# A change to a kernel

A Trainium2 kernel in raw Bass. Each change is traced through the code before it is run; then its result is given, and at the end why.

## The kernel

This version passes the check below. Parts that the changes do not touch are left out, as marked.

~~~python
import concourse.bass as bass
from concourse import mybir
from contextlib import ExitStack
def gnn_moe_layer_kernel(
    nc: bass.Bass,
    x: bass.AP,
    src: bass.AP,
    dst: bass.AP,
    edge_weight: bass.AP,
    gnn_W: bass.AP,
    gnn_bias: bass.AP,
    gamma: bass.AP,
# ... lines 13 to 18 left out
    b2: bass.AP,
    h_table: bass.AP,
    edge_list: bass.AP,
    out: bass.AP,
):
    fp32 = mybir.dt.float32
    fp16 = mybir.dt.float16
    bf16 = mybir.dt.bfloat16
    i32 = mybir.dt.int32
# ... lines 28 to 30 left out
    AX = mybir.AxisListType
    ds = bass.ds
    P = 128
    N, D = x.shape
    E = src.shape[0]
    NE, _, HID = W1.shape
    KD = D // P
    KH = HID // P
    NT = -(-N // P)
    PAD = NT * P - N
    EPS = 1e-5
    WSCALE = 64.0
    GC = 4
    NG = 4
    TC = GC * NG
    COLS = E // P
    LEFT = E - COLS * P
# ... lines 48 to 54 stand in the diff
    QC = 4
    QROWS = QC * P
    MAXQ = E // QROWS + 1 + NT
    SLOTS = 32
# ... lines 59 to 61 left out
    assert BLK == SLOTS and -(-MAXQ // RQ) + 1 <= edge_list.shape[0] // (BLK * P)
    assert QROWS == 512 and RQ == 8 and GQ == 2
    SB = 4
    NSB = (NT - 2) // SB
    assert NT == 2 + SB * NSB and NSB % 2 == 0
    NHC = NE * KH
    YPS = SB * NE + SB
    assert YPS % 3 == 0
    ctx = ExitStack()
    with ctx:
        ctx.enter_context(nc.allow_non_contiguous_dma(reason="small constants, one element per row"))
        def sb(name, shape, dt):
            return ctx.enter_context(nc.sbuf_tensor(name, shape, dt))
        def sem(name):
            return ctx.enter_context(nc.semaphore(name))
        chosen = sb("chosen", [P, GC, NB], fp32)
        w_high = sb("w_high", [P, CH], fp16)
        pos_f = sb("pos_f", [P, TC], fp32)
        pos_i = sb("pos_i", [P, TC], i32)
# ... lines 81 to 88 stand in the diff
        nch_f = sb("nch_f", [P, NB], fp32)
        ones_f = sb("ones_f", [P, P], fp32)
        start_f = sb("start_f", [P, NB + 1], fp32)
        start_i = sb("start_i", [P, NB + 1], i32)
        some_i = sb("some_i", [P, NB + 1], i32)
        gstart_i = sb("gstart_i", [P, NB + 1], i32)
        gahead_i = sb("gahead_i", [P, NB], i32)
        run_row = sb("run_row", [1, 1, NB], fp32)
        blocks_f = sb("blocks_f", [P, 1], fp32)
        blocks_i = sb("blocks_i", [P, 1], i32)
        blocks_n = sb("blocks_n", [P, 1], i32)
        ident = sb("ident", [P, P], fp32)
        iota_i = sb("iota_i", [P, P], i32)
        iota_h = sb("iota_h", [P, P], fp16)
        iota_b = sb("iota_b", [P, NB], bf16)
        ones_b = sb("ones_b", [P, P], bf16)
        before_b = sb("before_b", [P, P], bf16)
        zero_h = sb("zero_h", [1, 512], fp16)
        one_h = sb("one_h", [1, P], fp16)
        bias_f = sb("bias_f", [1, D], fp32)
        bias_hl = sb("bias_hl", [1, 2 * D], fp16)
# ... lines 110 to 114 left out
        b2_t = sb("b2_t", [P, SB, D], fp32)
        w_t = sb("w_t", [P, KD, D], fp32)
        w1h = sb("w1h", [P, NE, KD, HID], fp16)
# ... lines 118 to 132 left out
        row_id = [sb(f"row_id{j}", [P, SEG], i32) for j in range(BLK // SEG)]
        stage = sb("stage", [P, SLOTS * 2 * D], fp16)
        room = sb("room", [P, 4 * CH], fp32)
        acc = sb("acc", [P, 2, SB, D], fp32)
        xT = [sb(f"xT{i}", [P, KD, P], fp32) for i in range(2)]
        xTh = sb("xTh", [P, 2, KD, SB * P], fp16)
        xTl = sb("xTl", [P, 2, KD, SB * P], fp16)
        h32 = sb("h32", [P, 4, 512], fp32)
        hh = sb("hh", [P, 2, KH, 512], fp16)
        hl = sb("hl", [P, 2, KH, 512], fp16)
# ... lines 143 to 155 left out
        target = room[:, 0:SLOTS * P].bitcast(fp16)
        dst_i = room[:, 0:CH].bitcast(i32)
        wgt = room[:, CH:2 * CH]
        bucket = room[:, 2 * CH:3 * CH]
        row_in_tile = room[:, 3 * CH:4 * CH]
        src_i = h32[:, :, :].rearrange("p a b -> p (a b)")[:, 0:CH].bitcast(i32)
# ... lines 162 to 167 stand in the diff
        psA, psH, psY, psT, psM = bank[0], bank[2:4], [bank[4], bank[5], bank[1]], bank[6], bank[7]
        ps_count, ps_run = bank[2], bank[0:2]
        s_pad = sem("s_pad")
        s_edges = sem("s_edges")
        s_small = sem("s_small")
        s_b2z = sem("s_b2z")
        s_const = sem("s_const")
        s_constv = sem("s_constv")
# ... lines 176 to 186 stand in the diff
        s_ranks = sem("s_ranks")
        s_read = sem("s_read")
# ... lines 189 to 195 stand in the diff
        s_ln = sem("s_ln")
        s_own = sem("s_own")
        s_lntr = sem("s_lntr")
        s_lnt = sem("s_lnt")
# ... lines 200 to 233 left out
        def reached(eng, s, value, gate=True):
            if isinstance(value, int):
                if value > 0:
                    eng.wait_ge(s, value)
                return
            eng.wait_ge(s, value)
            if gate:
                eng.sem_inc(s_gate, 1)
        clear_v = edge_list.rearrange("(p a) c -> p (a c)", p=P)
        NCLR = clear_v.shape[1] // zeros_rec.shape[1]
        assert NCLR * zeros_rec.shape[1] == clear_v.shape[1]
# ... lines 245 to 248 left out
        @block.sync
        def _(sp):
            sp.wait_ge(s_pad, 3)
            for t, a in ((src_i, src), (dst_i, dst), (wgt, edge_weight)):
# ... lines 253 to 258 stand in the diff
                sp.dma_start(bet[:, k:k + 1], beta[k * P:(k + 1) * P].rearrange("(p c) -> p c", c=1)).then_inc(s_small, 16)
                sp.dma_start(wr_t[:, k, :], Wr[k * P:(k + 1) * P, :]).then_inc(s_small, 16)
                sp.dma_start(w_t[:, k, :], gnn_W[k * P:(k + 1) * P, :]).then_inc(s_small, 16)
            for e in range(NE):
                for m in range(KH):
                    sp.dma_start(b1_t[:, e * KH + m:e * KH + m + 1],
                                 b1[e, m * P:(m + 1) * P].rearrange("(p c) -> p c", c=1)).then_inc(s_small, 16)
            for q in range(SB):
                sp.dma_start(b2_t[32 * q:32 * q + NE, q, :], b2[:, :]).then_inc(s_small, 16)
            sp.dma_start(br_t[:, :], br.rearrange("(a n) -> a n", a=1)).then_inc(s_small, 16)
            sp.dma_start(bias_f[:, :], gnn_bias.rearrange("(a n) -> a n", a=1)).then_inc(s_small, 16)
            for n in range(2 * NE):
                e, second = n // 2, n % 2
                if n >= NWS:
                    sp.wait_ge(s_wlo, n - NWS + 1)
                w = (W2[e].rearrange("(k p) n -> p k n", p=P) if second
# ... lines 275 to 284 stand in the diff
            reached(sp, s_hhl, 1)
            sp.dma_start(h_table[0:P - PAD, :], hrow_hl[PAD:P, :]).then_inc(s_hst, 16)
            with sp.Fori(2, NT) as b:
                reached(sp, s_ln, b)
                sp.dma_start(xt[0][:, :], x[ds(b * P - PAD, P), :]).then_inc(s_xload, 16)
                reached(sp, s_hhl, b)
                sp.dma_start(h_table[ds((b - 1) * P - PAD, P), :], hrow_hl[:, :]).then_inc(s_hst, 16)
            reached(sp, s_hhl, NT)
# ... lines 293 to 300 stand in the diff
                             list_v[ds(b, 1), :, :].rearrange("b p n -> p (b n)")).then_inc(s_recl, 16)
            def relay(b):
                reached(sp, s_tgt, (b - 2) * RG)
                load_block(b + 1)
                reached(sp, s_recl, 16 * (b + 2))
                for k in range(SLOTS):
                    reached(sp, s_gat[k], 16 * (b + 1), gate=False)
                    if k % QC == QC - 1:
                        sp.sem_inc(s_gath, 1)
            load_block(0)
            sp.wait_ge(s_recl, 16)
            for b in range(3):
                relay(b)
            with sp.Fori(3, blocks) as b:
                relay(b)
        @block.gpsimd
        def _(pool):
            nc.gpsimd.memset(ident[:, :], 0.0).then_inc(s_const, 1)
            nc.gpsimd.memset(before_b[:, :], 1.0).then_inc(s_const, 1)
            nc.gpsimd.iota(iota_i[:, :], pattern=[[1, P]], base=0, channel_multiplier=0).then_inc(s_const, 1)
            pool.wait_ge(s_const, 3)
            nc.gpsimd.affine_select(out=ident[:, :], in_=ident[:, :], compare_op=ALU.not_equal, fill=1.0,
                                    base=0, pattern=[[-1, P]], channel_multiplier=1).then_inc(s_const, 1)
            nc.gpsimd.affine_select(out=before_b[:, :], in_=before_b[:, :], compare_op=ALU.is_gt, fill=0.0,
                                    base=0, pattern=[[1, P]], channel_multiplier=-1).then_inc(s_const, 1)
            for n in range(2 * NE):
                e, second = n // 2, n % 2
                hi = (w2h if second else w1h)[:, e, :, :].rearrange("p k n -> p (k n)")
# ... lines 329 to 349 stand in the diff
                reached(pool, s_gath, (b - 1) * RQ + (j + 1) * SEG // QC)
                first = ((b % RECB) * BLK + j * SEG) * 4
                nc.gpsimd.tensor_copy(row_id[j][:, :], rec[:, ds(first, SEG * 4)].rearrange(
                    "p (r c) -> p r c", c=4)[:, :, 0]).then_inc(s_ids, 1)
            def gather(b):
                reached(pool, s_recl, 16 * (b + 1))
                ids(b, 0)
                for j in range(BLK // SEG):
# ... lines 358 to 360 left out
                    for k in range(j * SEG, (j + 1) * SEG):
                        if k % QC == 0:
                            reached(pool, s_summed, b * RQ + k // QC + 1)
                        pool.indirect_dma_start(
                            out=stage[:, k * 2 * D:(k + 1) * 2 * D], out_offset=None, in_=h_table[:, :],
                            in_offset=bass.IndirectOffsetOnAxis(ap=row_id[j][:, k % SEG:k % SEG + 1], axis=0),
                        ).then_inc(s_gat[k], 16)
            gather(0)
            with pool.Fori(1, blocks) as b:
                gather(b)
        @block.scalar
        def _(act):
            for n in range(2 * NE):
# ... lines 374 to 391 stand in the diff
                        nc.scalar.activation(lnt[:, :, :].rearrange("p k n -> p (k n)"), psT[:, 0:KD * P],
                                             ACT.Copy).then_inc(s_lnt, 1)
                    if tile and g == 3:
                        reached(act, s_hmm, i + 1)
                        reached(act, s_hst, 16 * i)
# ... lines 397 to 407 stand in the diff
                act.dma_start(xt[par][:, :], x[ds(b * P - PAD, P), :]).then_inc(s_xl[par], 16)
            def transposed(b, par, spar, q):
                reached(act, s_tr, b + 1)
                reached(act, s_lgm, b - 1)
                reached(act, s_xTl, b - 1)
                for k in range(KD):
                    nc.scalar.activation(xT[par][:, k, :], psT[:, k * P:(k + 1) * P], ACT.Identity,
                                         scale=gam[:, k:k + 1], bias=bet[:, k:k + 1])
                for k in range(KD):
                    last = nc.scalar.activation(xTh[:, spar, k, q * P:(q + 1) * P], psT[:, k * P:(k + 1) * P],
                                                ACT.Identity, scale=gam[:, k:k + 1], bias=bet[:, k:k + 1])
                last.then_inc(s_xTh, 1)
            def gelus(f, e):
# ... lines 421 to 423 left out
                for m in range(KH):
                    reached(act, s_w1, n0 + m + 1)
                    reached(act, s_hl, n0 + m - 3)
                    nc.scalar.activation(h32[:, m, :], psH[m % 2][:, :], ACT.Gelu,
                                         scale=1.0 / WSCALE, bias=b1_t[:, e * KH + m:e * KH + m + 1])
                    nc.scalar.activation(hh[:, e % 2, m, :], psH[m % 2][:, :], ACT.Gelu,
                                         scale=1.0 / WSCALE,
# ... lines 431 to 434 left out
            def weights_T(f):
                reached(act, s_wtr, f + 1)
                nc.scalar.activation(wT[:, :], psM[:, P:2 * P], ACT.Copy).then_inc(s_wT, 1)
# ... lines 438 to 451 left out
            def store(f, fpar):
                reached(act, s_yadd, (f + 1) * YPS)
                if isinstance(f, int) and f == 0:
                    act.dma_start(out[0:P - PAD, :], acc[PAD:P, 0, 0, :]).then_inc(s_ost, 16)
                    act.dma_start(out[P - PAD:2 * P - PAD, :], acc[:, 0, 1, :]).then_inc(s_ost, 16)
# ... lines 457 to 460 left out
            act.wait_ge(s_hrow, NT)
            act.dma_start(xt[0][PAD:P, :], x[0:P - PAD, :]).then_inc(s_xl[0], 16)
            act.dma_start(xt[1][:, :], x[P - PAD:2 * P - PAD, :]).then_inc(s_xl[1], 16)
# ... lines 464 to 467 left out
            def pair(j, last):
                for h in range(2):
                    s, f = 2 * j + 1 + h, 2 * j + h
                    for q in range(SB):
                        b = 2 + (2 * j + h) * SB + q
                        more = not (last and h == 1 and q == SB - 1)
# ... lines 474 to 476 left out
            with act.Fori(1, NSB // 2 - 1) as j:
# ... lines 478 to 484 left out
        def _(dve):
            nc.vector.memset(src_i[:, COLS:CH], N).then_inc(s_pad, 1)
            nc.vector.memset(dst_i[:, COLS:CH], 0).then_inc(s_pad, 1)
            nc.vector.memset(wgt[:, COLS:CH], 0.0).then_inc(s_pad, 1)
# ... lines 489 to 497 stand in the diff
            nc.vector.memset(one_h[:, :], 1.0)
            nc.vector.memset(start_f[:, 0:1], 0.0)
            nc.vector.memset(acc[:, 0, :, :].rearrange("p q d -> p (q d)"), 0.0)
# ... lines 501 to 503 left out
            nc.vector.memset(ix[:, :, :].rearrange("p q n -> p (q n)"), 0)
            nc.vector.memset(wfull[:, :, :].rearrange("p q n -> p (q n)"), 0.0)
            dve.wait_ge(s_const, 3)
# ... lines 507 to 512 stand in the diff
            def then(ins):
                own[0] += 1
                ins.then_inc(s_prep, 1)
                dve.wait_ge(s_prep, own[0])
            dve.wait_ge(s_edges, 16 * 6)
            then(nc.vector.tensor_scalar(src_i[:, :], src_i[:, :], PAD, None, ALU.add))
            row_bits, bucket_bits = row_in_tile[:, :].bitcast(i32), bucket[:, :].bitcast(i32)
            then(nc.vector.tensor_scalar(row_bits, src_i[:, :], P - 1, None, ALU.bitwise_and))
# ... lines 521 to 547 stand in the diff
            then(nc.vector.tensor_tensor_scan(start_f[:, 1:NB + 1], ones_f[:, 0:NB], nch_f[:, :], 0.0,
                                              ALU.mult, ALU.add))
            then(nc.vector.tensor_copy(start_i[:, :], start_f[:, :]))
            then(nc.vector.tensor_scalar(run_row[0:1, 0, :], start_f[0:1, 0:NB], float(QROWS), None, ALU.mult))
            then(nc.vector.tensor_scalar(blocks_i[:, :], start_f[:, NT:NT + 1], float(RQ - 1), None, ALU.add))
            then(nc.vector.tensor_scalar(blocks_n[:, :], blocks_i[:, :], 3, None, ALU.logical_shift_right))
            then(nc.vector.tensor_scalar(some_i[:, :], start_f[:, :], float(GQ - 1), None, ALU.add))
            then(nc.vector.tensor_scalar(gstart_i[:, :], some_i[:, :], 1, None, ALU.logical_shift_right))
            then(nc.vector.tensor_scalar(some_i[:, :], start_f[:, :], float(RQ), None, ALU.add))
            then(nc.vector.tensor_scalar(some_i[:, :], some_i[:, :], 1, None, ALU.logical_shift_right))
            then(nc.vector.tensor_tensor(gahead_i[:, :], some_i[:, 0:NB], gstart_i[:, 1:NB + 1], ALU.min))
            dve.sem_inc(s_tables, 1)
            def normalise(out_ap, in_ap, s, base, twice=False):
# ... lines 561 to 563 left out
                reached(dve, s, base + 2, gate=False)
                if twice:
                    nc.vector.tensor_scalar(ve[:, :], mv[:, 1:2], 1.0 + EPS, EPS * EPS, ALU.mult, ALU.add).then_inc(s, 1)
                else:
                    nc.vector.tensor_scalar(ve[:, :], mv[:, 1:2], EPS, None, ALU.add).then_inc(s, 1)
                reached(dve, s, base + 3, gate=False)
                nc.vector.tensor_scalar(rs[:, :].bitcast(i32), ve[:, :].bitcast(i32), -0.5, float(0x5F3759DF),
                                        ALU.mult, ALU.add).then_inc(s, 1)
                nc.vector.tensor_scalar(vh[:, :], ve[:, :], -0.5, None, ALU.mult).then_inc(s, 1)
                for k in range(3):
                    reached(dve, s, base + 5 + 2 * k, gate=False)
                    nc.vector.scalar_tensor_tensor(rq[:, :], rs[:, :], rs[:, 0:1], vh[:, :], ALU.mult,
                                                   ALU.mult).then_inc(s, 1)
                    reached(dve, s, base + 6 + 2 * k, gate=False)
                    nc.vector.scalar_tensor_tensor(rs[:, :], rq[:, :], 1.5, rs[:, :], ALU.add,
# ... lines 579 to 584 stand in the diff
                nc.vector.tensor_copy(run_row[0:1, 0, :],
                                      ps_run[g % 2][0:1, GC * NB:(GC + 1) * NB]).then_inc(s_run, 1)
                for c in range(GC):
                    last = nc.vector.scalar_tensor_tensor(
                        chosen[:, c, :], ps_run[g % 2][:, c * NB:(c + 1) * NB], 1.0, onehot[:, g, c, :], ALU.mult, ALU.mult,
                        accum_out=pos_f[:, g * GC + c:g * GC + c + 1])
                last.then_inc(s_read, 1)
            def split_row(n):
# ... lines 593 to 605 stand in the diff
                        reached(dve, s_lntr, i)
                        normalise(zb[0][:, :], xt[0][:, :], s_own, OWN * i).then_inc(s_ln, 1)
                reached(dve, s_read, (i + 1) * NG, gate=False)
                nc.vector.tensor_copy(pos_i[:, :], pos_f[:, :]).then_inc(s_pos, 1)
                reached(dve, s_pos, 5 * i + 1, gate=False)
                nc.vector.tensor_scalar(pos_a[:, :], pos_i[:, :], -BLK * P, None, ALU.bitwise_and).then_inc(s_pos, 1)
                nc.vector.tensor_scalar(pos_b[:, :], pos_i[:, :], P - 1, 5, ALU.bitwise_and,
                                        ALU.logical_shift_left).then_inc(s_pos, 1)
                nc.vector.tensor_scalar(pos_c[:, :], pos_i[:, :], 7, BLK - 1, ALU.logical_shift_right,
                                        ALU.bitwise_and).then_inc(s_pos, 1)
                reached(dve, s_pos, 5 * i + 4, gate=False)
# ... lines 617 to 631 stand in the diff
                at = (g % RG) * (GQ * QC * 2 * P)
                field = (g % (RECB * RG)) * (GQ * QC * 4)
                for c in range(GQ * QC):
                    for part in range(2):
                        last = nc.vector.tensor_scalar(
                            target[:, ds(at + (2 * c + part) * P, P)], iota_h[:, :],
                            rec[:, ds(field + 4 * c + 1, 1)], rec[:, ds(field + 4 * c + 2 + part, 1)],
                            ALU.is_equal, ALU.mult)
                last.then_inc(s_tgt, 1)
            def table(t, b, biggest):
                return dve.value_load(t[0:1, ds(b, 1)], min_val=0, max_val=biggest)
            def ahead(b, k):
                first, end = table(gstart_i, b, MAXQ), table(gahead_i, b, MAXQ)
                with dve.If(first + k < end):
                    if k < 2:
                        target_rows(first + k)
                    else:
                        with dve.Fori(first + k, end) as g:
                            target_rows(g)
            def rest(b):
                first, end = table(gahead_i, b, MAXQ), table(gstart_i, b + 1, MAXQ)
                with dve.If(first < end):
                    with dve.Fori(first, end) as g:
                        target_rows(g)
            def epilogue(b, par, spar, q, loads, s):
                rows = acc[:, spar, q, :]
                reached(dve, s_agg, b + 1, gate=False)
                reached(dve, s_xl[par], 16 * loads, gate=False)
                if not isinstance(s, int) or s > 1:
                    reached(dve, s_ost, 16 * s, gate=False)
                nc.vector.tensor_tensor(rows, xt[par][:, :], psA[:, 0:D], ALU.add).then_inc(s_own3, 1)
                reached(dve, s_own3, OWN3 * b + 1, gate=False)
                nc.vector.tensor_tensor(rows, rows, psA[:, D:2 * D], ALU.add).then_inc(s_x1, 1)
                reached(dve, s_x1, b + 1, gate=False)
                reached(dve, s_tr, b - 1, gate=False)
                normalise(zb[par][:, :], rows, s_own3, OWN3 * b + 1, twice=True).then_inc(s_z, 1)
            def x_low(b, par, spar, q):
                reached(dve, s_xTh, b + 1, gate=False)
                nc.vector.tensor_tensor(xTl[:, spar, :, q * P:(q + 1) * P], xT[par][:, :, :],
                                        xTh[:, spar, :, q * P:(q + 1) * P], ALU.subtract).then_inc(s_xTl, 1)
# ... lines 672 to 678 left out
            def finalise(s):
                base = 8 * s
                reached(dve, s_top, 2 * (SB * s + 2), gate=False)
                nc.vector.tensor_tensor(diff[:, :], mx[:, :, 1], mx[:, :, 0], ALU.subtract).then_inc(s_diff, 1)
                nc.vector.tensor_copy(ixf[:, :, :], ix[:, :, 0:2]).then_inc(s_fin, 1)
                reached(dve, s_exp, s + 1, gate=False)
                nc.vector.tensor_scalar(den[:, :], ex[:, :], 1.0, WSCALE, ALU.add, ALU.mult).then_inc(s_fin, 1)
# ... lines 686 to 688 left out
                nc.vector.tensor_tensor(tw[:, :, 1], ex[:, :], tw[:, :, 0], ALU.mult).then_inc(s_fin, 1)
                for k, eq in enumerate((eq0, eq1)):
                    nc.vector.tensor_tensor(eq[:, :, :], iota8[:, :, :], ixf[:, :, k:k + 1].to_broadcast([P, SB, NE]),
                                            ALU.is_equal).then_inc(s_fin, 1)
                reached(dve, s_fin, base + 6, gate=False)
                for k, eq in enumerate((eq0, eq1)):
                    nc.vector.tensor_tensor(eq[:, :, :], eq[:, :, :], tw[:, :, k:k + 1].to_broadcast([P, SB, NE]),
                                            ALU.mult).then_inc(s_fin, 1)
                reached(dve, s_fin, base + 8, gate=False)
                reached(dve, s_wtr, s, gate=False)
                nc.vector.tensor_tensor(wfull[:, :, 0:NE], eq0[:, :, :], eq1[:, :, :], ALU.add).then_inc(s_wf, 1)
            def h_low(f, e):
                for m in range(KH):
                    reached(dve, s_hh, f * NHC + e * KH + m + 1, gate=False)
                    nc.vector.tensor_tensor(hl[:, e % 2, m, :], h32[:, m, :], hh[:, e % 2, m, :],
                                            ALU.subtract).then_inc(s_hl, 1)
            def add_b2(f, fpar):
                reached(dve, s_wf, f + 1, gate=False)
                for q in range(SB):
                    reached(dve, s_y, f * YPS + q + 1, gate=False)
                    nc.vector.tensor_tensor(acc[:, fpar, q, :], acc[:, fpar, q, :], psY[q % 3][:, 0:D],
                                            ALU.add).then_inc(s_yadd, 1)
            def add_expert(f, fpar, e):
                for q in range(SB):
# ... lines 713 to 715 left out
                    nc.vector.scalar_tensor_tensor(acc[:, fpar, q, :], psY[(SB + e * SB + q) % 3][:, 0:D], wfull[:, q, e:e + 1],
                                                   acc[:, fpar, q, :], ALU.mult, ALU.add).then_inc(s_yadd, 1)
            def step(s, q, f, spar, b, loads, more=True):
# ... lines 719 to 739 left out
                if b is not None:
                    top2(b, q)
                if f is not None and q == SB - 1:
                    add_expert(f, 1 - spar, 2 * q + 1)
# ... lines 744 to 749 stand in the diff
            for q in range(2):
                step(0, q, None, 0, q, 1)
            def pair(j, last):
                for h in range(2):
                    for q in range(SB):
                        b = 2 + (2 * j + h) * SB + q
                        step(2 * j + 1 + h, q, 2 * j + h, 1 - h, b, 2 + 4 * j + 2 * h + q // 2,
                             not (last and h == 1 and q == SB - 1))
            pair(0, False)
            with dve.Fori(1, NSB // 2 - 1) as j:
                pair(j, False)
            pair(NSB // 2 - 1, True)
            for q in range(SB):
                step(None, q, NSB, 1, None, None, False)
        @block.tensor
        def _(pe):
# ... lines 766 to 788 stand in the diff
                    copies = ps[:, 0:(GC + 1) * NB].rearrange("p (c b) -> p c b", b=NB)
                    nc.tensor.matmul(copies, ones_f[0:1, 0:P], run_row[0:1, :, :].to_broadcast([1, GC + 1, NB]),
                                     start=True, stop=False)
                    for c in range(GC):
                        n = GC - c
                        nc.tensor.matmul(copies[:, c + 1:, :], ones_b[:, :],
                                         onehot[:, g, c:c + 1, :].to_broadcast([P, n, NB]), start=False, stop=False)
                    nc.tensor.matmul(ps[:, 0:NG_B], before_b[:, :], flat[g], start=False,
                                     stop=True).then_inc(s_ranks, 1)
                    if tile and g == 1:
                        reached(pe, s_ln, i + 1)
                        reached(pe, s_lnt, i)
                        for k in range(KD):
                            last = nc.tensor.transpose(psT[:, k * P:(k + 1) * P], zb[0][:, k * P:(k + 1) * P], ident[:, :])
                        last.then_inc(s_lntr, 1)
                    if tile and g == 2:
                        reached(pe, s_lnt, i + 1)
                        reached(pe, s_hrow, i)
                        for k in range(KD):
                            last = nc.tensor.matmul(psM[:, 0:D], lnt[:, k, :], w_t[:, k, :], start=(k == 0),
# ... lines 809 to 814 stand in the diff
            with pe.Fori(NT, TURNS) as i:
                turn(i, False)
            pe.wait_ge(s_bias, 3)
            pe.wait_ge(s_wlo, 2 * NE)
            pe.wait_ge(s_hrow, NT)
            pe.wait_ge(s_read, TURNS * NG)
            pe.sem_inc(s_summed, RQ)
            def chunks(b):
                reached(pe, s_x1, b)
                nc.tensor.matmul(psA[:, :], one_h[:, :], bias_hl[:, :], start=True, stop=False)
                lo_t = pe.value_load(start_i[0:1, ds(b, 1)], min_val=0, max_val=MAXQ)
                hi_t = pe.value_load(start_i[0:1, ds(b + 1, 1)], min_val=1, max_val=MAXQ)
                with pe.Fori(lo_t, hi_t) as t:
                    reached(pe, s_tgt, t // GQ + 1)
                    at, rows = (t % RQ) * (QC * 2 * P), (t % RQ) * (QC * 2 * D)
                    for c in range(QC):
                        nc.tensor.matmul(psA[:, :], target[:, ds(at + 2 * c * P, P)],
                                         stage[:, ds(rows + 2 * c * D, 2 * D)], start=False, stop=False)
                        last = nc.tensor.matmul(psA[:, 0:D], target[:, ds(at + (2 * c + 1) * P, P)],
                                                stage[:, ds(rows + 2 * c * D, D)], start=False, stop=False)
                    last.then_inc(s_summed, 1)
                nc.tensor.matmul(psA[:, :], zero_h[:, 0:P], zero_h[:, :], start=False,
                                 stop=True).then_inc(s_agg, 1)
            def transposes(b, par):
                reached(pe, s_z, b + 1)
                reached(pe, s_xTh, b)
                for k in range(KD):
                    last = nc.tensor.transpose(psT[:, k * P:(k + 1) * P], zb[par][:, k * P:(k + 1) * P], ident[:, :])
                last.then_inc(s_tr, 1)
            def logits(b, par):
# ... lines 845 to 847 left out
                for k in range(KD):
                    last = nc.tensor.matmul(psM[:, 0:NE], xT[par][:, k, :], wr_t[:, k, :], start=False,
                                            stop=(k == KD - 1))
                last.then_inc(s_lgm, 1)
            def hidden(f, fpar, e):
                for m in range(KH):
                    reached(pe, s_hh, f * NHC + e * KH + m - 1)
                    col = slice(m * P, (m + 1) * P)
                    for k in range(KD):
                        wh, wl = w1h[:, e, k, col], w1l[:, e, k, col]
                        xh, xl = xTh[:, fpar, k, :], xTl[:, fpar, k, :]
                        for n, (a, c) in enumerate(((wh, xh), (wh, xl), (wl, xh))):
                            last = nc.tensor.matmul(psH[m % 2][:, :], a, c, start=(k == 0 and n == 0),
                                                    stop=(k == KD - 1 and n == 2))
                    last.then_inc(s_w1, 1)
            def expert(f, e):
                reached(pe, s_hl, f * NHC + (e + 1) * KH)
                for q in range(SB):
                    reached(pe, s_yadd, f * YPS + SB + e * SB + q - 2)
                    rows = slice(q * P, (q + 1) * P)
                    for m in range(KH):
                        ah, al = hh[:, e % 2, m, rows], hl[:, e % 2, m, rows]
                        for n, (a, c) in enumerate(((ah, w2h), (ah, w2l), (al, w2h))):
                            last = nc.tensor.matmul(psY[(SB + e * SB + q) % 3][:, 0:D], a, c[:, e, m, :], start=(m == 0 and n == 0),
                                                    stop=(m == KH - 1 and n == 2))
                    last.then_inc(s_y, 1)
# ... lines 874 to 916 left out
def kernel(**inputs):
# ... lines 918 to 930 left out
    edge_list = nc.dram_tensor("edge_list", (66 * 4096, 4), f32).ap()
# ... lines 932 to 935 left out
~~~

## The check

Each version is built for the chip and then run in the instruction-level simulator with its race detector on. The run must end, and the outputs must be finite and agree with the reference within bounds. A version can fail by a data race, a semaphore race, a deadlock, NaN or inf, wrong values, a read of memory that it has not written, or a refusal by the build. The simulator fills memory that was never written with NaN and refuses most reads of bytes that still belong to an earlier tile.

## Change 1, to the kernel above

~~~diff
--- before.py
+++ after.py
@@ -48,7 +48,7 @@
     TURNS = -(-(COLS + (LEFT > 0)) // TC)
     CH = TURNS * TC
     NB = NT + 2
-    assert NB * GC <= 512 and NT < TURNS and PAD > 0
+    assert NB * GC <= 512 and NT < TURNS - 2 and NT % 2 == TURNS % 2 == 0 and PAD > 0
     BLK = 32
     SEG = 8
     RECB = 4
@@ -81,8 +81,11 @@
         pos_a = sb("pos_a", [P, TC], i32)
         pos_b = sb("pos_b", [P, TC], i32)
         pos_c = sb("pos_c", [P, TC], i32)
-        list_row = [sb(f"list_row{g}", [P, GC], i32) for g in range(NG)]
-        record = [sb(f"record{g}", [P, GC, 4], fp32) for g in range(NG)]
+        list_row = [[sb(f"list_row{t}_{g}", [P, GC], i32) for g in range(NG)] for t in range(2)]
+        record = [[sb(f"record{t}_{g}", [P, GC, 4], fp32) for g in range(NG)] for t in range(2)]
+        bucket_h = sb("bucket_h", [P, CH], fp16)
+        bucket_no = sb("bucket_no", [P, NB], fp32)
+        cnt_part = sb("cnt_part", [P, NB], fp32)
         cnt_f = sb("cnt_f", [P, NB], fp32)
         cnt_i = sb("cnt_i", [P, NB], i32)
         nch_i = sb("nch_i", [P, NB], i32)
@@ -162,6 +165,8 @@
         zeros_rec = hh[:, :, :, :].rearrange("p a b c -> p (a b c)").bitcast(fp32)[:, 0:1056]
         onehot = hl[:, :, :, :].rearrange("p a b c -> p (a b c)").bitcast(bf16)[:, 0:TC * NB].rearrange(
             "p (g c b) -> p g c b", g=NG, c=GC)
+        compared = hl[:, :, :, :].rearrange("p a b c -> p (a b c)")[:, 0:2 * CH].rearrange(
+            "p (n c) -> p n c", n=2)
         wstage = stage[:, :].bitcast(fp32).rearrange("p (a b) -> p a b", b=KD * HID)
         NWS = wstage.shape[1]
         bank = [ctx.enter_context(nc.psum_tensor(f"bank{i}", [P, 512], fp32)) for i in range(8)]
@@ -176,11 +181,10 @@
         s_wload = [sem(f"s_wload{i}") for i in range(NWS)]
         s_whi = sem("s_whi")
         s_wlo = sem("s_wlo")
-        s_wtmp = sem("s_wtmp")
         s_bias = sem("s_bias")
         s_prep = sem("s_prep")
         s_oh = sem("s_oh")
-        s_ohused = sem("s_ohused")
+        s_cntp = sem("s_cntp")
         s_counted = sem("s_counted")
         s_tables = sem("s_tables")
         s_run = sem("s_run")
@@ -189,7 +193,7 @@
         s_pos = sem("s_pos")
         s_row = sem("s_row")
         s_rec = sem("s_rec")
-        s_scat = [sem(f"s_scat{g}") for g in range(NG)]
+        s_scat = [[sem(f"s_scat{t}_{g}") for g in range(NG)] for t in range(2)]
         s_clear = sem("s_clear")
         s_zt = sem("s_zt")
         s_xload = sem("s_xload")
@@ -253,6 +257,10 @@
                 sp.dma_start(t[:, 0:COLS], a[0:COLS * P].rearrange("(p c) -> p c", p=P)).then_inc(s_edges, 16)
                 sp.dma_start(t[0:LEFT, COLS:COLS + 1],
                              a[COLS * P:E].rearrange("(p c) -> p c", c=1)).then_inc(s_edges, 16)
+            sp.wait_ge(s_zt, 1)
+            for i in range(NCLR):
+                w_ = zeros_rec.shape[1]
+                sp.dma_start(clear_v[:, i * w_:(i + 1) * w_], zeros_rec[:, :]).then_inc(s_clear, 16)
             sp.wait_ge(s_b2z, 1)
             for k in range(KD):
                 sp.dma_start(gam[:, k:k + 1], gamma[k * P:(k + 1) * P].rearrange("(p c) -> p c", c=1)).then_inc(s_small, 16)
@@ -275,10 +283,6 @@
                      else W1[e].rearrange("(k p) n -> p k n", p=P))
                 dst_w = wstage[:, n % NWS, :].rearrange("p (k n) -> p k n", k=KH if second else KD)
                 sp.dma_start(dst_w, w).then_inc(s_wload[n % NWS], 16)
-            sp.wait_ge(s_zt, 1)
-            for i in range(NCLR):
-                w_ = zeros_rec.shape[1]
-                sp.dma_start(clear_v[:, i * w_:(i + 1) * w_], zeros_rec[:, :]).then_inc(s_clear, 16)
             sp.dma_start(xt[0][PAD:P, :], x[0:P - PAD, :]).then_inc(s_xload, 16)
             reached(sp, s_ln, 1)
             sp.dma_start(xt[0][:, :], x[P - PAD:2 * P - PAD, :]).then_inc(s_xload, 16)
@@ -293,8 +297,9 @@
             sp.dma_start(h_table[(NT - 1) * P - PAD:N, :], hrow_hl[:, :]).then_inc(s_hst, 16)
             sp.wait_ge(s_tables, 1)
             blocks = sp.value_load(blocks_n[0:1, 0:1], min_val=-(-NT // RQ), max_val=-(-MAXQ // RQ))
-            for g in range(NG):
-                sp.wait_ge(s_scat[g], 16 * GC * TURNS)
+            for t in range(2):
+                for g in range(NG):
+                    sp.wait_ge(s_scat[t][g], 16 * GC * (TURNS // 2))
             list_v = edge_list.rearrange("(b p r) c -> b p (r c)", p=P, r=BLK)
             def load_block(b):
                 sp.dma_start(rec[:, ds((b % RECB) * BLK * 4, BLK * 4)],
@@ -329,21 +334,22 @@
                 lo = (w2l if second else w1l)[:, e, :, :].rearrange("p k n -> p (k n)")
                 slot = wstage[:, n % NWS, :]
                 pool.wait_ge(s_whi, n + 1)
-                nc.gpsimd.tensor_scalar(slot, slot, WSCALE, None, ALU.mult).then_inc(s_wtmp, 1)
-                pool.wait_ge(s_wtmp, n + 1)
                 nc.gpsimd.tensor_tensor(lo, slot, hi, ALU.subtract).then_inc(s_wlo, 1)
             pool.wait_ge(s_clear, 16 * NCLR)
-            def scatter(i):
+            def scatter(i, par):
                 for g in range(NG):
                     reached(pool, s_row, (i * NG + g) + 1)
                     reached(pool, s_rec, (i * NG + g) + 1)
                     for c in range(GC):
                         pool.indirect_dma_start(
-                            out=edge_list[:, :], out_offset=bass.IndirectOffsetOnAxis(ap=list_row[g][:, c:c + 1], axis=0),
-                            in_=record[g][:, c, :], in_offset=None).then_inc(s_scat[g], 16)
-            scatter(0)
-            with pool.Fori(1, TURNS) as i:
-                scatter(i)
+                            out=edge_list[:, :],
+                            out_offset=bass.IndirectOffsetOnAxis(ap=list_row[par][g][:, c:c + 1], axis=0),
+                            in_=record[par][g][:, c, :], in_offset=None).then_inc(s_scat[par][g], 16)
+            scatter(0, 0)
+            scatter(1, 1)
+            with pool.Fori(1, TURNS // 2) as j:
+                scatter(2 * j, 0)
+                scatter(2 * j + 1, 1)
             blocks = pool.value_load(blocks_n[0:1, 0:1], min_val=-(-NT // RQ), max_val=-(-MAXQ // RQ))
             pool.wait_ge(s_hst, 16 * NT)
             def ids(b, j):
@@ -374,18 +380,21 @@
                 e, second = n // 2, n % 2
                 hi = (w2h if second else w1h)[:, e, :, :].rearrange("p k n -> p (k n)")
                 act.wait_ge(s_wload[n % NWS], 16 * (n // NWS + 1))
-                nc.scalar.activation(hi, wstage[:, n % NWS, :], ACT.Copy, scale=WSCALE).then_inc(s_whi, 1)
+                nc.scalar.activation(hi, wstage[:, n % NWS, :], ACT.Copy, scale=WSCALE)
+                nc.scalar.activation(wstage[:, n % NWS, :], wstage[:, n % NWS, :], ACT.Copy,
+                                     scale=WSCALE).then_inc(s_whi, 1)
             act.wait_ge(s_small, 16 * NSMALL)
             nc.scalar.activation(bias_hl[0:1, 0:D], bias_f[:, :], ACT.Copy).then_inc(s_bias, 1)
             act.wait_ge(s_tables, 1)
-            def turn(i, tile):
+            def turn(j, par, tile):
+                i = 2 * j + par
                 for g in range(NG):
-                    reached(act, s_scat[g], 16 * GC * i)
+                    reached(act, s_scat[par][g], 16 * GC * j)
                     col = ds(i * TC + g * GC, GC)
-                    nc.scalar.activation(record[g][:, :, 0], dst_i[:, col], ACT.Copy)
-                    nc.scalar.activation(record[g][:, :, 1], row_in_tile[:, col], ACT.Copy)
-                    nc.scalar.activation(record[g][:, :, 2], w_high[:, col], ACT.Copy)
-                    nc.scalar.activation(record[g][:, :, 3], wgt[:, col], ACT.Copy).then_inc(s_rec, 1)
+                    nc.scalar.activation(record[par][g][:, :, 0], dst_i[:, col], ACT.Copy)
+                    nc.scalar.activation(record[par][g][:, :, 1], row_in_tile[:, col], ACT.Copy)
+                    nc.scalar.activation(record[par][g][:, :, 2], w_high[:, col], ACT.Copy)
+                    nc.scalar.activation(record[par][g][:, :, 3], wgt[:, col], ACT.Copy).then_inc(s_rec, 1)
                     if tile and g == 1:
                         reached(act, s_lntr, i + 1)
                         reached(act, s_hmm, i)
@@ -397,11 +406,14 @@
                         reached(act, s_hhl, i)
                         nc.scalar.activation(hrow_hl[:, 0:D], psM[:, 0:D], ACT.Copy)
                         nc.scalar.activation(hrow[:, :], psM[:, 0:D], ACT.Copy).then_inc(s_hrow, 1)
-            turn(0, True)
-            with act.Fori(1, NT) as i:
-                turn(i, True)
-            with act.Fori(NT, TURNS) as i:
-                turn(i, False)
+            turn(0, 0, True)
+            turn(0, 1, True)
+            with act.Fori(1, NT // 2) as j:
+                turn(j, 0, True)
+                turn(j, 1, True)
+            with act.Fori(NT // 2, TURNS // 2) as j:
+                turn(j, 0, False)
+                turn(j, 1, False)
             act.wait_ge(s_tables, 1)
             def load_x(b, par):
                 reached(act, s_x1, b - 1)
@@ -489,9 +501,11 @@
             nc.vector.memset(b2_t[:, :, :].rearrange("p q d -> p (q d)"), 0.0).then_inc(s_b2z, 1)
             nc.vector.memset(zeros_rec[:, :], 0.0)
             nc.vector.memset(xt[0][:, :], 0.0)
-            for g in range(NG):
-                last = nc.vector.memset(record[g][:, :, :].rearrange("p c r -> p (c r)"), 0.0)
+            for t in range(2):
+                for g in range(NG):
+                    last = nc.vector.memset(record[t][g][:, :, :].rearrange("p c r -> p (c r)"), 0.0)
             last.then_inc(s_zt, 1)
+            nc.vector.memset(cnt_part[:, :], 0.0)
             nc.vector.memset(ones_b[:, :], 1.0)
             nc.vector.memset(ones_f[:, :], 1.0)
             nc.vector.memset(zero_h[:, :], 0.0)
@@ -507,6 +521,7 @@
             nc.vector.tensor_copy(iota_h[:, :], iota_i[:, :])
             for q in range(SB):
                 nc.vector.tensor_copy(iota8[:, q, :], iota_i[:, 0:NE])
+            nc.vector.tensor_copy(bucket_no[:, :], iota_i[:, 0:NB])
             nc.vector.tensor_copy(iota_b[:, :], iota_i[:, 0:NB]).then_inc(s_constv, 1)
             dve.wait_ge(s_constv, 1)
             own = [0]
@@ -521,27 +536,23 @@
             then(nc.vector.tensor_copy(row_in_tile[:, :], row_bits))
             then(nc.vector.tensor_scalar(bucket_bits, src_i[:, :], 7, None, ALU.logical_shift_right))
             then(nc.vector.tensor_copy(bucket[:, :], bucket_bits))
+            then(nc.vector.tensor_copy(bucket_h[:, :], bucket[:, :]))
+            UNROLL = 14
+            assert NT % UNROLL == 0 and UNROLL % 2 == 0
+            def count(n):
+                for u in range(UNROLL):
+                    k = n * UNROLL + u
+                    reached(dve, s_cntp, k - 1, gate=False)
+                    nc.vector.tensor_scalar(compared[:, u % 2, :], bucket_h[:, :], bucket_no[:, ds(k, 1)], 0.0,
+                                            ALU.is_equal, ALU.add,
+                                            accum_out=cnt_part[:, ds(k, 1)]).then_inc(s_cntp, 1)
+            count(0)
+            with dve.Fori(1, NT // UNROLL) as n:
+                count(n)
             then(nc.vector.tensor_copy(w_high[:, :], wgt[:, :]))
             then(nc.vector.tensor_tensor(wgt[:, :], wgt[:, :], w_high[:, :], ALU.subtract))
-            dve.wait_ge(s_bias, 1)
-            nc.vector.tensor_tensor(bias_hl[0:1, D:2 * D], bias_f[:, :], bias_hl[0:1, 0:D],
-                                    ALU.subtract).then_inc(s_bias, 1)
-            b2_all = b2_t[:, :, :].rearrange("p q d -> p (q d)")
-            nc.vector.tensor_scalar(b2_all, b2_all, WSCALE, None, ALU.mult).then_inc(s_bias, 1)
-            def build(i, g, used):
-                reached(dve, used, (i - 1) * NG + g + 1, gate=False)
-                for c in range(GC):
-                    last = nc.vector.tensor_scalar(onehot[:, g, c, :], iota_b[:, :],
-                                                   bucket[:, ds(i * TC + g * GC + c, 1)], None, ALU.is_equal)
-                last.then_inc(s_oh, 1)
-            for g in range(NG):
-                build(0, g, s_ohused)
-            with dve.Fori(1, TURNS) as i:
-                for g in range(NG):
-                    build(i, g, s_ohused)
             dve.wait_ge(s_counted, 1)
-            then(nc.vector.tensor_reduce(cnt_f[:, :], ps_count[:, 0:GC * NB].rearrange("p (c b) -> p b c", c=GC),
-                                         AX.X, ALU.add))
+            then(nc.vector.tensor_copy(cnt_f[:, :], ps_count[:, 0:NB]))
             then(nc.vector.tensor_scalar(cnt_i[:, :], cnt_f[:, :], float(QROWS - 1), None, ALU.add))
             then(nc.vector.tensor_scalar(nch_i[:, :], cnt_i[:, :], 9, None, ALU.logical_shift_right))
             then(nc.vector.tensor_scalar(nch_f[:, :], nch_i[:, :], 1.0, None, ALU.max))
@@ -579,6 +590,12 @@
                                                    ALU.mult).then_inc(s, 1)
                 reached(dve, s, base + OWN, gate=False)
                 return nc.vector.tensor_scalar(out_ap, in_ap, mv[:, 0:1], rs[:, 0:1], ALU.subtract, ALU.mult)
+            def build(i, g):
+                reached(dve, s_ranks, (i - 1) * NG + g + 1, gate=False)
+                for c in range(GC):
+                    last = nc.vector.tensor_scalar(onehot[:, g, c, :], iota_b[:, :],
+                                                   bucket[:, ds(i * TC + g * GC + c, 1)], None, ALU.is_equal)
+                last.then_inc(s_oh, 1)
             def select(i, g):
                 reached(dve, s_read, i * NG + g, gate=False)
                 reached(dve, s_ranks, i * NG + g + 1, gate=False)
@@ -593,13 +610,15 @@
                 reached(dve, s_hrow, n + 1, gate=False)
                 nc.vector.tensor_tensor(hrow_hl[:, D:2 * D], hrow[:, :], hrow_hl[:, 0:D],
                                         ALU.subtract).then_inc(s_hhl, 1)
-            def turn(i, tile):
-                build(i, 0, s_ranks)
+            def turn(j, par, tile, last=False):
+                i = 2 * j + par
                 for g in range(NG):
                     if g + 1 < NG:
-                        build(i, g + 1, s_ranks)
+                        build(i, g + 1)
+                    elif not last:
+                        build(i + 1, 0)
                     select(i, g)
-                    if tile and g == 2 and not isinstance(i, int):
+                    if tile and g == 2 and not (isinstance(i, int) and i == 0):
                         split_row(i - 1)
                     if tile and g == 0:
                         reached(dve, s_xload, 16 * (i + 1))
@@ -617,15 +636,21 @@
                 nc.vector.tensor_tensor(pos_b[:, :], pos_b[:, :], pos_c[:, :], ALU.bitwise_or).then_inc(s_pos, 1)
                 reached(dve, s_pos, 5 * i + 5, gate=False)
                 for g in range(NG):
-                    reached(dve, s_scat[g], 16 * GC * i, gate=False)
-                    nc.vector.tensor_tensor(list_row[g][:, :], pos_a[:, g * GC:(g + 1) * GC],
+                    reached(dve, s_scat[par][g], 16 * GC * j, gate=False)
+                    nc.vector.tensor_tensor(list_row[par][g][:, :], pos_a[:, g * GC:(g + 1) * GC],
                                             pos_b[:, g * GC:(g + 1) * GC], ALU.bitwise_or).then_inc(s_row, 1)
-            turn(0, True)
-            with dve.Fori(1, NT) as i:
-                turn(i, True)
+            build(0, 0)
+            turn(0, 0, True)
+            turn(0, 1, True)
+            with dve.Fori(1, NT // 2) as j:
+                turn(j, 0, True)
+                turn(j, 1, True)
             split_row(NT - 1)
-            with dve.Fori(NT, TURNS) as i:
-                turn(i, False)
+            with dve.Fori(NT // 2, TURNS // 2 - 1) as j:
+                turn(j, 0, False)
+                turn(j, 1, False)
+            turn(TURNS // 2 - 1, 0, False)
+            turn(TURNS // 2 - 1, 1, False, last=True)
             def target_rows(g):
                 reached(dve, s_gath, GQ * (g + 1), gate=False)
                 reached(dve, s_summed, GQ * (g + 1), gate=False)
@@ -744,6 +769,11 @@
                 if b is not None and q == (1 if f is None else SB - 1):
                     finalise(s)
             dve.wait_ge(s_recl, 16)
+            dve.wait_ge(s_bias, 1)
+            nc.vector.tensor_tensor(bias_hl[0:1, D:2 * D], bias_f[:, :], bias_hl[0:1, 0:D],
+                                    ALU.subtract).then_inc(s_bias, 1)
+            b2_all = b2_t[:, :, :].rearrange("p q d -> p (q d)")
+            nc.vector.tensor_scalar(b2_all, b2_all, WSCALE, None, ALU.mult).then_inc(s_bias, 1)
             dve.wait_ge(s_rec, TURNS * NG)
             for k in range(3):
                 ahead(0, k)
@@ -766,23 +796,14 @@
             pe.wait_ge(s_constv, 1)
             flat = [onehot[:, g, :, :].rearrange("p c b -> p (c b)") for g in range(NG)]
             NG_B = GC * NB
-            nc.tensor.matmul(ps_count[:, 0:NG_B], zero_h[:, 0:P], zero_h[:, 0:NG_B], start=True, stop=False)
-            def count(i):
-                for g in range(NG):
-                    reached(pe, s_oh, i * NG + g + 1)
-                    nc.tensor.matmul(ps_count[:, 0:NG_B], ones_b[:, :], flat[g], start=False,
-                                     stop=False).then_inc(s_ohused, 1)
-            count(0)
-            with pe.Fori(1, TURNS) as i:
-                count(i)
-            nc.tensor.matmul(ps_count[:, 0:NG_B], zero_h[:, 0:P], zero_h[:, 0:NG_B], start=False,
+            pe.wait_ge(s_cntp, NT)
+            nc.tensor.matmul(ps_count[:, 0:NB], ones_f[:, :], cnt_part[:, :], start=True,
                              stop=True).then_inc(s_counted, 1)
-            GROUPS = TURNS * NG
             pe.wait_ge(s_tables, 1)
             def turn(i, tile):
                 for g in range(NG):
                     group = i * NG + g
-                    reached(pe, s_oh, GROUPS + group + 1)
+                    reached(pe, s_oh, group + 1)
                     reached(pe, s_run, group)
                     reached(pe, s_read, group - 1)
                     ps = ps_run[g % 2]
@@ -809,6 +830,7 @@
                                                     stop=(k == KD - 1))
                         last.then_inc(s_hmm, 1)
             pe.wait_ge(s_small, 16 * NSMALL)
+            pe.wait_ge(s_const, 5)
             turn(0, True)
             with pe.Fori(1, NT) as i:
                 turn(i, True)
~~~

### Trace

1. Hunks in order.
- Assert: NT and TURNS even, NT < TURNS - 2.
- `list_row`, `record` and `s_scat` doubled by parity; new `bucket_h`, `bucket_no`, `cnt_part`.
- `compared`: fp16 view of the first 2·CH elements of `hl`, aliasing `onehot`.
- `s_wtmp` and `s_ohused` removed, `s_cntp` added.
- SP: the `edge_list` clear moves ahead of the small loads; final waits `s_scat[t][g] >= 16*GC*(TURNS//2)`.
- Pool: the slot scaling is removed; `scatter` runs in pairs.
- ACT: a second activation scales `wstage` in place and carries `s_whi`; `turn` runs in pairs.
- DVE: new memsets, `bucket_no`, `bucket_h`, the `count` loop, `cnt_f` copied from `ps_count`; `build` runs one group ahead; the bias and `b2` ops move later.
- PE: one count matmul into bank 2; `s_oh` waits lose `GROUPS`; `pe.wait_ge(s_const, 5)` added.

2. Sizes. N and E are not printed. `NT == 2 + 4*NSB` with NSB even gives NT ≡ 2 mod 8, and `NB*4 <= 512` gives NT ≤ 126. `NT % 14 == 0` then leaves 42 or 98. `clear_v` has 66·4096·4/128 = 8448 columns, so NCLR = 8. With D = 256 (`psA[:, D:2*D]` fills 512) and `wstage` slots serving both W1 and W2, `hl` holds 2·KH·512 elements; `h32` has four rows, so KH ≤ 4 and at most 4096. `src_i` already needs CH ≤ 2048, so 2·CH ≤ 4096 fits when KH = 4. SBUF grows by 2·CH bytes (at most 4 KiB) plus about 1.1 KiB; the total cannot be formed.

3. ACT weight scaling. Does the in-place write overtake the preceding read of the same slot?
- First instruction: `activation(hi, wstage[...], Copy, scale=WSCALE)` reads the slot, with no increment.
- Second: reads and writes the slot, and increments `s_whi`.
- This is a same-engine write after read. The Trainium skill, "PSUM — Partial Sum Buffer", states that the ScalarE queue is strict FIFO. The second instruction writes element j only after streaming up to it, behind the first one's reads.
- Pool waits `s_whi >= n+1`, then computes `lo = slot - hi` = 64w − fp16(64w), the value it had before.
- The refill of the slot waits `s_wlo >= n - NWS + 1`, which follows both ACT instructions.

4. Edge-list clear and the `hh`/`hl` aliases. `zeros_rec` is memset before the `record` memsets, the last of which raises `s_zt`; SP waits for it. `s_zt` and `s_b2z` are both raised at DVE's start, so the earlier position cannot block. `compared` lies in `hl`, `zeros_rec` in `hh`: disjoint. Pool's `wait_ge(s_clear, 16*NCLR)` stays ahead of the scatters.

5. Count loop inputs. `cnt_part` is memset and `bucket_no` copied before the `iota_b` copy that raises `s_constv`, and DVE waits on it. `bucket_h` is written under `then`. Bucket values up to NT ≤ 98 are exact in fp16. Padding sources equal N + PAD = NT·128, so bucket NT.

6. Count loop ordering. For k = 0 and 1 the value is −1 or 0, so no wait; they write rows 0 and 1. k = 2 waits `s_cntp >= 1`, so k = 0 has finished with row 0. k = 14 (n = 1, u = 0) waits 13, covering k = 12. The last, k = NT−1, waits NT−2. PE waits `s_cntp >= NT` and sums `cnt_part` over partitions with `ones_f`, `start=True`, both fp32. Whether the builder accepts an fp16 main output beside an fp32 accumulator, the Trainium skill does not say; the summed values are 0 and 1, and the accumulator is fp32.

7. Are columns NT and NT+1 harmed by no longer being counted? `cnt_part` there is 0, so `nch_f` = max(0, 1) = 1. `start_f[0..NT]` depends only on counts 0..NT−1. The padding edges start at `start_f[NT]*512` and take consecutive ranks as before, with weight 0. `start_f[NT+1]` can shrink; it feeds `gstart_i[NT+1]` and `gahead_i[NT]`, used only for b = NT, which is no tile. Nothing real shifts.

8. `compared` against `onehot`. `build(0,0)` overwrites the bytes of row 0. DVE first waits `s_counted >= 1`, which follows `s_cntp >= NT`. That wait orders the reuse.

9. Build, select and PE counts. `s_oh` is now raised only by `build`: group G raises it to G+1, and PE waits `group + 1`.
- `build(i+1, 0)` waits `s_ranks >= i*4 + 1`: PE has finished group (i, 0). DVE's own read of `onehot[:, 0]` in `select(i, 0)` is covered by the `s_read` waits of `select(i,1)` and `select(i,2)`.
- `build(i, g+1)` waits `(i-1)*4 + g + 2`, met a turn earlier.
- `select(i, 3)` needs `s_ranks >= 4i+4`; PE needs `s_oh >= 4i+4`, `s_run >= 4i+3`, `s_read >= 4i+2`, all raised earlier.
- `last=True` stops the total at TURNS·4. With i = 1 an int, `split_row(0)` now runs, as the loop did before.

10. Scatter parity. Turn (j, par) raises `s_scat[par][g]` by 64. ACT and DVE wait 64·j before rewriting `record[par][g]` and `list_row[par][g]`. At j = 1, par = 0 the wait is 64. Increments of turn j cannot arrive before that wait passes, because Pool needs `s_row` and `s_rec` at i·4+g+1. The last trip gives 64·TURNS/2, matching SP. Integer cases: `s_hst >= 16` at ACT turn 1, `s_lntr >= 1` at DVE turn 1; both have producers earlier in their streams.

11. Moved bias ops. They sit after `dve.wait_ge(s_recl, 16)`. SP's `load_block(0)` needs `s_tables`, `s_hhl` and `s_scat`, none dependent on `s_bias`. PE waits `s_bias >= 3` before `chunks`, and Pool's gathers wait on PE's `s_summed`, but DVE raises both increments before `ahead`. `s_bias >= 1` comes from ACT after `s_small`, so the `b2_t` loads have landed. DVE's wait for 1 precedes its own increments, so only ACT can meet it.

12. Removed waits. DVE no longer waits `s_bias >= 1` before the turns, so it loses the transitive knowledge of `s_small` and `s_whi`. The printed DVE turn code reads `xt[0]` behind `s_xload` and no small constants. PE keeps `s_small`, and `s_const >= 5` now covers `ident` and `before_b` directly. ACT's reads of `w_high` and `wgt` follow `s_tables`, raised after both `then` writes. `ps_count` is read under `then` before bank 2 serves `psH`.

13. Weighing. No deadlock, miscount or unwritten read follows from the printed lines. The riskiest new access is ACT's in-place write of `wstage` behind its own unsignalled read; `.then_inc(s_whi, 1)` closes it for Pool. Next come the aliased `compared` rows, closed by `dve.wait_ge(s_counted, 1)`, and the unformed SBUF total. The forecast is a pass.

Verdict before the run: it passes the check (chance of passing: 66 in 100).

### Result

The version passed the check.

## Why change 1 passed

A near version failed with a data race:

~~~text
RaceCondition: Single-core race (core 0)
READ(before_b) without proper synchronization with prior op WRITE(before_b) which is Pool instruction #10, but this READ is only synchronized with Pool instructions through #8.
Prior Instruction I-410 :  PL TensorScalarAffineSelect out=[dt.bfloat16@before_b_set:[[128, 128], [1, 128]]] in=[R[Pool_zero], dt.bfloat16@before_b_set:[[128, 128], [1, 128]]] base=0 pattern=[[1, 128]] channel_multiplier=-1 compare_op=AluOpType.is_gt fill_value=nan  update:S[s_const]++1
[cut]
~~~

From that version to this one:

~~~diff
--- before.py
+++ after.py
@@ -831,4 +831,5 @@
                         last.then_inc(s_hmm, 1)
             pe.wait_ge(s_small, 16 * NSMALL)
+            pe.wait_ge(s_const, 5)
             turn(0, True)
             with pe.Fori(1, NT) as i:
~~~

The weakest place was PE's read of `before_b` in `nc.tensor.matmul(ps[:, 0:NG_B], before_b[:, :], flat[g], ...)`. Pool finishes `before_b` with its second `affine_select`. The deciding rule comes from the Trainium skill ("Trainium Architecture — The Big Picture"): engines are ordered only through semaphores.

The write and the read also stand in the original kernel, whose printed PE code has no wait on `s_const`. A chain likely protected them there (not run): Pool raises `s_wlo` after the selects, SP waits on it for loads with `n >= NWS`, ACT waits on those loads and raises `s_bias`, and DVE ran `dve.wait_ge(s_bias, 1)` before raising `s_oh` and `s_tables`. The change moves that wait to after the turns, leaving only `dve.wait_ge(s_const, 3)` to reach PE through `s_constv`.

`pe.wait_ge(s_const, 5)` closes the gap. Three increments come first, Pool waits for 3, and the two selects add one each, so 5 means both have completed.

The near version lacks only that line. Its message names the write, I-410, Pool #10, and says the read was synchronized through #8, likely the `iota` that brings `s_const` to 3. The reader is likely this matmul, the only printed use of `before_b` outside Pool.

The trace in hindsight. Step 12 decided it: "`s_const >= 5` now covers `ident` and `before_b` directly". It did not trace the `s_wlo` chain that the moved `s_bias` wait cut, and step 13 ranked the `wstage` write as riskiest instead.

Step 2 inferred sizes that are not printed, and its 1.1 KiB holds for NT = 98 (at NT = 42 it is about 0.7 KiB). Step 7's "used only for b = NT" rests on left-out callers of `ahead` and `rest`, and its list of what `start_f[NT+1]` feeds is incomplete: `run_row` also takes it, harmlessly, since no edge has bucket NT+1. Step 3's claim that the write streams behind the read is a guess beyond FIFO issue order; the simulator accepted it, and the chip is not run.

The result settles that SBUF fits, that `compared` fits in `hl`, and that the builder accepts an fp16 output beside an fp32 accumulator.

To carry over. When a change to a raw Bass kernel moves or removes a wait, list what every downstream engine knew only through that wait, one-time constants such as `before_b` included. Check that each reader still has a semaphore path to the last write.
